# A change to a kernel

A Trainium2 kernel in raw Bass. Each change is traced through the code before it is run; then its result is given, and at the end why.

## The inputs

From the reference program:

~~~python
kernel_name = 'mk_seq_postln_d2_jaxref_r8_01b096'
~~~

The reference program's inputs, by name, type and shape:

~~~text
L0_attn_hidden: float32 [2, 1024, 128]
L0_attn_Wk: float32 [128, 128]
L0_attn_Wv: float32 [128, 128]
L0_attn_Wr: float32 [128, 128]
L0_attn_Wo: float32 [128, 128]
L0_attn_time_decay: float32 [128]
L0_attn_time_first: float32 [128]
L0_attn_time_mix_key: float32 [128]
L0_attn_time_mix_value: float32 [128]
L0_attn_time_mix_receptance: float32 [128]
L0_ffn_kernel: bfloat16 [128, 128]
L0_ffn_input_scale: float32 [1]
L0_ffn_kernel_scale: float32 [1]
L0_ffn_bias: bfloat16 [128]
L1_attn_W_in: float32 [512, 128]
L1_attn_conv_w: float32 [256, 4]
L1_attn_conv_b: float32 [256]
L1_attn_k_ssm: float32 [256, 512]
L1_attn_D_skip: float32 [256]
L1_attn_W_out: float32 [128, 256]
L1_ffn_w_r1: float32 [128, 32]
L1_ffn_b_r1: float32 [32]
L1_ffn_w_r2: float32 [32, 8]
L1_ffn_b_r2: float32 [8]
L1_ffn_w_h1: float32 [128, 32]
L1_ffn_b_h1: float32 [32]
L1_ffn_w_h2: float32 [32, 1]
L1_ffn_b_h2: float32 [1]
L1_ffn_expert_w1: float32 [8, 256, 64]
L1_ffn_expert_b1: float32 [8, 64]
L1_ffn_expert_w2: float32 [8, 64, 384]
L1_ffn_expert_b2: float32 [8, 384]
L1_ffn_w_s1: float32 [256, 64]
L1_ffn_b_s1: float32 [64]
L1_ffn_w_s2: float32 [64, 384]
L1_ffn_b_s2: float32 [384]
L1_ffn_shared_weight: float32 []
L1_ffn_w_f1: float32 [128, 256]
L1_ffn_b_f1: float32 [256]
L1_ffn_w_f2: float32 [256, 128]
L1_ffn_b_f2: float32 [128]
L1_ffn_integration_weight: float32 [128]
L1_ffn_mu: float32 [128]
~~~

## The kernel

This version passes the check below. Parts that the changes do not touch are left out, as marked.

~~~python
from contextlib import ExitStack
import numpy as np
import concourse.bass as bass
from concourse import mybir
ALU = mybir.AluOpType
ACT = mybir.ActivationFunctionType
F32 = mybir.dt.float32
BF16 = mybir.dt.bfloat16
U32 = mybir.dt.uint32
P = 128
BATCH = 2
SEQ = 1024
WIN = 256
CHUNKS = SEQ // WIN
TOK = BATCH * WIN
TILES = TOK // P
HALVES = WIN // P
INNER = 256
CC = INNER // P
TAPS = 4
# ... lines 21 to 24 left out
CTRL = 3 * P
ROUNDS = 2
RING = 4
# ... lines 28 to 36 left out
SLOTS = 3
RHID = 32
EPS = 1e-5
DT = 0.1
# ... lines 41 to 43 left out
V_MU, V_IW, V_BS2, V_BF2 = 14, 15, 16, 19
V_PM3 = 20
V_ALL = 23
# ... lines 47 to 60 left out
B_SIN, B_SK, B_SW, B_BH2 = range(4)
B_ALL = 4
C_ID, C_FWD = 0, P
# ... lines 64 to 90 left out
class Steps:
    def __init__(self, eng, sem):
        self.eng, self.sem, self.base, self.n = eng, sem, 0, 0
    def chunk(self, c, per):
        self.base, self.n, self.per = c * per, 0, per
    def go(self, ins):
        ins.then_inc(self.sem, 1)
        self.n += 1
    def wait(self):
        self.eng.wait_ge(self.sem, self.base + self.n)
    def link(self, ins):
        self.go(ins)
        self.wait()
    def end(self):
        assert self.n == self.per, (self.n, self.per)
def variance(dve, steps, y, scratch, var_ready, shift=None):
# ... lines 107 to 121 left out
        ins = dve.tensor_scalar(dst[:, j, :], y[:, j, :], mv[:, j, 0:1], rstd[:, j:j + 1], ALU.subtract, ALU.mult)
# ... lines 123 to 125 left out
def after(eng, sem, count):
    if not isinstance(count, int) or count > 0:
        eng.wait_ge(sem, count)
def two_layers(nc, x_tok, x_feat, vecs, bias8, rows, bcast, biasE, w_a, w_b, k_time, d_skip, w_c, w64, w32, const, consts, out):
    ds = bass.ds
    with ExitStack() as keep:
        def sb(name, shape, dt=F32, stack=keep):
            return stack.enter_context(nc.sbuf_tensor(name, shape, dt))
        def ps(name, shape, dt=F32, stack=keep):
            return stack.enter_context(nc.psum_tensor(name, shape, dt))
        def sem(name):
            return keep.enter_context(nc.semaphore(name))
        PIECES = BATCH + CC
        def project_time(pe, dst, n, h):
            if h == 0:
                pe.matmul(dst.rearrange("p (h c) -> p h c", h=HALVES), ones3, rowsplit[:, R_CONV:R_CONV + INNER].unsqueeze(1).to_broadcast([3, HALVES, INNER]),
                          start=True, stop=False)
            at = dst[:, h * INNER:(h + 1) * INNER]
            for tap in range(TAPS):
                ins = pe.matmul(at, h2w[:, n, h * P + tap:h * P + tap + P], wconv[:, tap, :], start=False, stop=(h == HALVES - 1 and tap == TAPS - 1))
            return ins
        def project_gate(pe, dst, n):
            return pe.matmul(dst.rearrange("p (b t) -> p b t", b=BATCH), wb[:, W_IN + INNER + (n - BATCH) * P:][:, 0:P],
                             h2w[:, :, TAPS - 1:TAPS - 1 + WIN], start=True, stop=True)
        def keep_piece(act, src, c, n):
            if n < BATCH:
                return act.activation(xtm[:, ds(c, 1), n * HALVES:(n + 1) * HALVES, :].rearrange("p a h c -> p (a h) c"),
                                      src.rearrange("p (h c) -> p h c", h=HALVES), ACT.Silu)
            return act.activation(zs[:, ds(c, 1), n - BATCH, :].rearrange("p a t -> p (a t)"), src, ACT.Silu)
        vec = sb("vec", [P, V_ALL])
        cst = sb("cst", [P, C_ALL])
        cstb = sb("cstb", [EXPERTS, S_ALL], BF16)
        bcs = sb("bcs", [P, B_ALL])
        ident = cst[:, C_ID:C_ID + P]
# ... lines 160 to 170 left out
        zs = sb("zs", [P, CHUNKS, CC, TOK])
        spec = sb("spec", [P, 2, 2, 2, INNER])
        SPN = BATCH * INNER
# ... lines 174 to 179 stand in the diff
        Z_ready = sem("Z_ready")
        inv_done = sem("inv_done")
# ... lines 182 to 188 left out
        bsteps = Steps(None, b_steps)
# ... lines 190 to 214 left out
        both = lambda a: a.rearrange("p r (b c) -> p r b c", b=BATCH)
# ... lines 216 to 218 left out
        def products_now(dve, c, e, banks, between=None):
            s = bsteps
            s.eng = dve
            xr, xi = wide(banks[0][:, :]), wide(banks[1][:, :])
            now, last = abc[:, c % 3, e, :, :], abc[:, (c - 1) % 3, e, :, :]
            dve.wait_ge(fwd_done, 2 * c + e + 1)
            if c == 0:
                s.go(dve.tensor_tensor(both(now), x2(xr), taps2(e, 0), ALU.mult))
            else:
                s.wait()
# ... lines 229 to 234 stand in the diff
                dve.tensor_tensor(wide(tt[:, 1, :]), xi, taps(e, 0, 0), ALU.mult).then_inc(prod_done, 1)
                dve.wait_ge(prod_done, 2 * c + e + 1)
                s.wait()
            if c == 0:
                dve.tensor_tensor(now[:, 0, :], now[:, 0, :], tt[:, 0, :], ALU.subtract).then_inc(Z_ready, 1)
                dve.tensor_tensor(now[:, 1, :], now[:, 1, :], tt[:, 1, :], ALU.add).then_inc(Z_ready, 1)
                dve.wait_ge(Z_ready, 2 * (e + 1))
# ... lines 242 to 250 stand in the diff
                dve.tensor_tensor(last[:, 0, :], now[:, 1, :], last[:, 0, :], ALU.add if e == 0 else ALU.subtract).then_inc(Z_ready, 1)
        def products_late(dve, c, e, banks):
            if c == CHUNKS - 1:
# ... lines 254 to 262 left out
            s.wait()
# ... lines 264 to 268 left out
        def gate(dve, c, cc, src):
            dve.wait_ge(inv_done, CC * c + cc + 1)
            dve.tensor_tensor(ys[:, cc, :], src[:, :], zs[:, c, cc, :], ALU.mult).then_inc(gate_done, 1)
# ... lines 272 to 287 left out
        with ExitStack() as st:
# ... lines 289 to 329 left out
            psk, psv, psr, pso, pst, psf, psp, psq = [ps(f"bankA{i}", [P, 512], F32, st) for i in range(8)]
            def round_fp8(steps, src, dst, tmp, r):
                eng = steps.eng
# ... lines 333 to 340 left out
            q_in = sem("q_in")
# ... lines 342 to 345 left out
            spec_kept = sem("spec_kept")
            decay_exp = sem("decay_exp")
            weights_mixed = sem("weights_mixed")
            columns_set = sem("columns_set")
# ... lines 350 to 354 left out
            conv_mixed = sem("conv_mixed")
# ... lines 356 to 381 left out
            window_placed = sem("window_placed")
# ... lines 383 to 390 stand in the diff
            def flat(ap3):
# ... lines 392 to 394 left out
            def valid(c):
                return not isinstance(c, int) or 0 <= c < CHUNKS
# ... lines 397 to 404 stand in the diff
                sp.dma_start(kbias[:, :], bias8[P:P + 1, :].rearrange("a n -> (a n)").partition_broadcast(P)).then_inc(q_in, 16)
                sp.dma_start(bcs[:, :], bcast[0:B_ALL].partition_broadcast(P)).then_inc(q_in, 16)
                sp.dma_start(bconv[:, :], bcast[B_ALL:B_ALL + TAPS * INNER].partition_broadcast(P)).then_inc(q_in, 16)
                sp.dma_start(hT[:, :, 1 + WIN:1 + SEQ], x_feat[:, :, WIN:SEQ]).then_inc(a_in, 16)
                sp.dma_start(wrh[:, :], w_c[:, 0:W_RH]).then_inc(c_in, 16)
                sp.dma_start(ws2[:, :], w64).then_inc(c_in, 16)
                sp.dma_start(w32s[:, :], w32).then_inc(c_in, 16)
                sp.dma_start(wout[:, :], w_b[:, W_OUT:W_B]).then_inc(wout_in, 16)
# ... lines 413 to 420 stand in the diff
                for part in range(3):
# ... lines 422 to 424 left out
                act.dma_start(wb[:, :], w_b[:, 0:W_OUT]).then_inc(b_in, 16)
# ... lines 426 to 436 stand in the diff
                        ins = act.activation(dst[:, j, :], y[:, j, :], ACT.Identity, scale=rstd[:, j:j + 1], bias=shift[:, j:j + 1])
                    ins.then_inc(ready, 1)
                def copy_key(c):
                    if valid(c):
                        act.wait_ge(k_done, c + 1)
                        after(act, dif_ready, c)
                        act.activation(ksb[:, :], psk[:, :], ACT.Copy).then_inc(k_copied, 1)
                def one(c):
                    if valid(c):
                        act.wait_ge(kvr_done, c + 1)
# ... lines 447 to 452 stand in the diff
                        scaled(y2, xall[:, (c - 2) * TILES:(c - 1) * TILES, :], norms[1], x2_ready)
                    if valid(c):
# ... lines 455 to 458 left out
                        act.activation(expo[:, 2, :], dif[:, :], ACT.Relu, scale=-1.0, bias=der[:, DTOP:DTOP + 1]).then_inc(relu_ready, 1)
                        act.wait_ge(relu_ready, c + 1)
                        act.activation(expo[:, 2, :], expo[:, 2, :], ACT.Exp, scale=-1.0, bias=der[:, DTOP:DTOP + 1]).then_inc(exp_out, 1)
                        copy_key(c + 1)
                    if valid(c - 2):
                        act.wait_ge(x2_turned, c - 1)
                        act.activation(h2T[:, :, ds((c - 2) * WIN + TAPS - 1, WIN)], pair(pst[:, :]), ACT.Copy).then_inc(h2_kept, 1)
                        act.wait_ge(h2_kept, c - 1)
                        after(act, piece_done, (c - 2) * PIECES)
                        act.activation(h2w[:, :, :], h2T[:, :, ds((c - 2) * WIN, TAPS - 1 + WIN)], ACT.Copy).then_inc(window_placed, 1)
                    if valid(c - 1):
                        act.wait_ge(rstd1, c)
                        after(act, y2_ready, c - 1)
                        scaled(pso[:, :].rearrange("p (j d) -> p j d", j=TILES), x1, norms[0], x1_ready)
                    if valid(c - 1):
                        act.wait_ge(x1_turned, c)
# ... lines 475 to 493 stand in the diff
                            pe.wait_ge(a_in, 16)
                        after(pe, k_copied, c)
                        pe.matmul(psk[:, :], wmix[:, 0, 0, :], cur(hT, c), start=True, stop=False)
                        pe.matmul(psk[:, :], wmix[:, 1, 0, :], prev(hT, c), start=False, stop=True).then_inc(k_done, 1)
                        after(pe, kv_copied, c)
                        for q, dst in ((1, psv), (2, psr)):
# ... lines 500 to 520 stand in the diff
                        for j in range(TILES):
                            ins = pe.transpose(pst[:, j * P:(j + 1) * P], xall[:, c * TILES + j, :], ident)
# ... lines 523 to 536 left out
                def one(c):
# ... lines 538 to 548 left out
                    if c == CHUNKS - 1:
                        pe.wait_ge(kv_copied, CHUNKS)
                        pe.wait_ge(piece_kept, BATCH)
# ... lines 552 to 570 stand in the diff
                        inverse_half(pe, 0, 0, psf)
# ... lines 572 to 585 stand in the diff
                            pe.wait_ge(taps_ready, 1)
                        for m in (2 * c, 2 * c + 1):
                            after(pe, spec_kept, m - 1)
# ... lines 589 to 593 left out
                pe.wait_ge(columns_set, 1)
# ... lines 595 to 602 stand in the diff
                pool.memset(mx[:, :, 0:1], -1e38)
                pool.memset(num[:, :, 0:1], 0.0)
# ... lines 605 to 610 stand in the diff
                    pool.tensor_tensor(shift[:, :], shift[:, :], rstd[:, :], ALU.mult).then_inc(ready, 1)
                def one(c):
                    if valid(c - 1):
                        pool.wait_ge(var1, c)
                        after(pool, x1_ready, c - 1)
                        factors(norms[0], rstd1)
                    if valid(c - 1):
                        pool.wait_ge(var2, c)
                        after(pool, x2_ready, c - 1)
                        factors(norms[1], rstd2)
                power = Steps(pool, power_steps)
                turns(pool, one)
# ... lines 623 to 630 stand in the diff
                for q in range(3):
                    for k, scale in enumerate((vec[:, V_MIX + q:V_MIX + q + 1], der[:, DOM + q:DOM + q + 1])):
                        dve.tensor_scalar(wmix[:, k, q, :], wa[:, q * P:(q + 1) * P], scale, None, ALU.mult).then_inc(weights_mixed, 1)
                dve.tensor_scalar(wa[:, W_O:W_O + P], wa[:, W_O:W_O + P], 0.5, None, ALU.mult).then_inc(weights_mixed, 1)
                def split(src, dst, masks, ready):
                    n, width = src.shape
                    for part in range(3):
                        s.link(dve.tensor_copy(parts[0:n, part, 0:width], src))
                        if part < 2:
                            s.link(dve.tensor_tensor(src, src, parts[0:n, part, 0:width], ALU.subtract))
                    s.link(dve.tensor_scalar(dst, parts[0:n, 0, 0:width], masks[0:n, 0:1], None, ALU.mult))
                    s.link(dve.scalar_tensor_tensor(dst, parts[0:n, 1, 0:width], masks[0:n, 1:2], dst, ALU.mult, ALU.add))
                    dve.scalar_tensor_tensor(dst, parts[0:n, 2, 0:width], masks[0:n, 2:3], dst, ALU.mult, ALU.add).then_inc(ready, 1)
                def linear_weights():
                    dve.wait_ge(q_in, 4 * 16)
# ... lines 646 to 683 left out
                def output_end(c):
                    rec.wait()
# ... lines 686 to 697 left out
                def residual_end(c):
# ... lines 699 to 701 left out
                    after(dve, x2_ready, c)
                    dve.wait_ge(x1_ready, c + 1)
                    dve.tensor_tensor(y2[:, :, :], x1[:, :, :], y2b[:, :, :], ALU.add).then_inc(y2_ready, 1)
# ... lines 705 to 710 stand in the diff
                    if c == 0:
                        linear_weights()
                    if valid(c - 1):
# ... lines 714 to 726 left out
                    if c == CHUNKS:
                        products(dve, 0, 0, (psk, psv))
                        rounded(c - 1)
                        split(bef[:, :], be2split[0:3 * EXPERTS, :], cst[:, C_PM:C_PM + 3], late_split)
# ... lines 731 to 740 stand in the diff
                dve.wait_ge(row_in, 16)
                split(rowf[:, :], rowsplit[:, :], vec[:, V_PM3:V_PM3 + 3], bias_split)
                dve.wait_ge(decay_exp, 1)
# ... lines 744 to 762 stand in the diff
            ranks = buf("ranks", [P, 2, TILES])
            lower = buf("lower", [P, TILES])
# ... lines 765 to 767 left out
            h = buf("h", [P, PAIRS, TOK])
            hsh = buf("hsh", [P, TOK])
# ... lines 770 to 796 stand in the diff
                def beta(j):
                    pair(j, BETA)
                    shared(j, BETA, GATE)
                def tail_around(j, fill):
                    for what in TAIL:
                        if what == "f2":
# ... lines 803 to 808 stand in the diff
                forward(1, 1)
                spread(0)
# ... lines 811 to 894 left out
            def numbers():
                table = {}
                def count(*key):
                    table[key] = len(table) + 1
                def spread(c):
                    for k in range(4):
                        count("spread", c, k)
                def pair(j, part, half=None):
                    count("ctl", j, 1, part, half)
                    count("ctl", j, 2, part, half)
                def shared(j, *some):
                    for part in some:
# ... lines 907 to 913 stand in the diff
                return N["ctl", j, slot, ALPHA if slot == 0 and JOBS[j][1] else GATE, None]
            def part_of(half):
                return slice(0, TOK) if half is None else slice(half * WIN, (half + 1) * WIN)
# ... lines 917 to 923 left out
                return (TILES_HM * j + k) % RING_HM
# ... lines 925 to 930 stand in the diff
                        continue
                    for b in range(BATCH):
                        sp.wait_ge(S["out_ready"], rounds_done(j) + 1 + (b if j == NJ - 1 else 0))
                        sp.dma_start(out[b, c * WIN:(c + 1) * WIN, :].rearrange("(h p) d -> p h d", p=P),
                                     xall[:, c * TILES + b * HALVES:c * TILES + (b + 1) * HALVES, :]).then_inc(S["out_sent"], 16)
# ... lines 936 to 941 stand in the diff
                def pow_last(k):
                    half = k - (CHUNKS - 1)
# ... lines 944 to 950 stand in the diff
                pow_long(3)
                for k in range(1, CHUNKS + 1):
# ... lines 953 to 958 stand in the diff
                    after(pe, S["kept"], n - RING)
                    return ring[n % RING]
                def turn(c):
# ... lines 962 to 965 left out
                    ins.then_inc(S["full"], 1)
                def route_hidden(c):
                    dst = bank(N["route", c])
                    pe.wait_ge(S["kept"], N["turn", c])
                    pe.matmul(dst[0:RHID, :], wrh[:, W_R1:W_R1 + RHID], x3T(c), start=True, stop=True).then_inc(S["full"], 1)
                def logits(c):
# ... lines 972 to 985 stand in the diff
                        for q in range(TILES):
                            if k < 2:
                                ins = pe.matmul(dst[:, q * P:(q + 1) * P], topb[c % 2][:, q, k:k + 1].to_broadcast([P, P]), identb[:, :], start=True, stop=True)
# ... lines 989 to 992 left out
                        ins.then_inc(S["full"], 1)
                    dst = bank(N["spread", c, 3])
                    pe.wait_ge(S["tg_ready"], c + 1)
                    for q in range(TILES):
                        ins = pe.matmul(dst[:, q * P:(q + 1) * P], tg[c % 2][:, q:q + 1].to_broadcast([P, P]), ident, start=True, stop=True)
                    ins.then_inc(S["full"], 1)
                def hidden(j, e):
                    c, rnd = JOBS[j]
                    if e == 0 and rnd == 1:
                        pe.wait_ge(S["refined"], state_job(c) + 1)
# ... lines 1003 to 1009 left out
                def pair(j, part, half=None):
# ... lines 1011 to 1028 left out
                def shared(j, *some):
# ... lines 1030 to 1034 left out
                def tail(j, what, half=None):
                    at = part_of(half)
                    dst = bank(N["tail", j, what, half])
                    if what == "f1a":
                        pe.wait_ge(S["xn_ready"], j + 1 + (half or 0))
# ... lines 1040 to 1044 left out
                    elif what == "f2":
                        pe.wait_ge(S["kept"], N["tail", j, "f1b", half])
                        pe.matmul(dst[:, at], wc[:, W_F2:W_F2 + P], hf[:, 0, at], start=True, stop=False)
                        ins = pe.matmul(dst[:, at], wc[:, W_F2 + P:W_F2 + 2 * P], hf[:, 1, at], start=False, stop=True)
                    else:
                        pe.wait_ge(S["kept"], N["tail", j, "h1", half])
                        ins = pe.matmul(dst[:, at], w32s[0:RHID, EXPERTS:EXPERTS + P], hh[:, at], start=True, stop=True)
                    ins.then_inc(S["full"], 1)
                def forward(c, e):
                    forward_half(pe, c, e, Xb)
                def inverse(c, cc):
                    if cc == 0:
                        pe.wait_ge(res_read, c)
                        inverses[0] += 1
# ... lines 1059 to 1067 stand in the diff
                        dst, tiles = Yb[1], range(TILES)
                        pe.wait_ge(gate_done, CC * inverses[0])
                        after(pe, S["out_ready"], turned_back[0])
                        turned_back[0] += 1
                    else:
                        dst, tiles = Xb[half], range(half * HALVES, (half + 1) * HALVES)
                        pe.wait_ge(prod_done, 2 * CHUNKS)
                    for q in tiles:
# ... lines 1076 to 1084 stand in the diff
                def turn(c):
                    src = bank(N["turn", c])
                    act.activation(x3T(c), src[:, :], ACT.Copy).then_inc(S["kept"], 1)
                def route_hidden(c):
                    src = bank(N["route", c])
                    act.activation(g1[0:RHID, :], src[0:RHID, :], ACT.Gelu, bias=vec[0:RHID, V_BR1:V_BR1 + 1]).then_inc(S["kept"], 1)
                def logits(c):
                    src = bank(N["logits", c])
                    after(act, S["picked"], c)
                    act.activation(lg[:, :, :].rearrange("p j e -> p (j e)"), src[:, 0:TILES * EXPERTS], ACT.Copy).then_inc(S["kept"], 1)
                def spread(c):
                    act.wait_ge(S["gap_ready"], c + 1)
                    act.activation(tg[c % 2][:, :], gap[c % 2][:, :], ACT.Tanh, scale=0.5).then_inc(S["tg_ready"], 1)
                    for k in range(2):
                        src = bank(N["spread", c, k])
                        act.activation(idx(c)[:, k, :], src[:, :], ACT.Copy).then_inc(S["kept"], 1)
                    if c >= 2:
# ... lines 1102 to 1108 stand in the diff
                    act.activation(cpair[:, 0, c % LIVE, :], src[:, :], ACT.Identity, scale=scal[:, HSW:HSW + 1], bias=scal[:, HSW:HSW + 1])
                    act.activation(cpair[:, 1, c % LIVE, :], src[:, :], ACT.Identity, scale=scal[:, NSW:NSW + 1], bias=scal[:, HSW:HSW + 1]).then_inc(S["kept"], 1)
                def hidden(j, e):
                    src = bank(N["hid", j, e])
                    if e == 0:
                        if j > 0:
                            act.wait_ge(S["full"], last_of(j - 1, 0))
                        act.activation(hsh[:, :], src[:, :], ACT.Gelu, bias=vec[:, V_BS1:V_BS1 + 1]).then_inc(S["kept"], 1)
                    else:
                        if e == 1:
                            after(act, S["hm_ready"], TILES_HM * j)
                        act.activation(h[:, e - 1, :], src[:, :], ACT.Gelu, bias=vec[:, V_BE1 + e - 1:V_BE1 + e]).then_inc(S["kept"], 1)
                def experts(j, slot, part, half=None):
# ... lines 1122 to 1128 left out
                    if part == BETA:
                        act.activation(sps[p][:, slot, :], src[:, :], ACT.Softplus).then_inc(S["kept"], 1)
# ... lines 1131 to 1133 left out
                def pair(j, part, half=None):
                    experts(j, 1, part, half)
                    experts(j, 2, part, half)
                def shared(j, *some):
                    p = j % 2
                    for part in some:
# ... lines 1140 to 1142 left out
                        if part == BETA:
                            act.activation(sps[p][:, 0, :], src[:, :], ACT.Softplus, bias=vec[:, V_BS2 + 1:V_BS2 + 2]).then_inc(S["kept"], 1)
                            act.activation(spare[:, j:j + 1], scal[0:1, 0:1], ACT.Gelu)
                        else:
                            dst = gts[p] if part == GATE else al
                            act.activation(dst[:, 0, :], src[:, :], ACT.Tanh, scale=0.5, bias=half[:, part:part + 1]).then_inc(S["kept"], 1)
                def tail(j, what, half=None):
                    at = part_of(half)
                    src = bank(N["tail", j, what, half])
                    if what in ("f1a", "f1b"):
                        q = int(what == "f1b")
                        act.activation(hf[:, q, at], src[:, at], ACT.Gelu, bias=vec[:, V_BF1 + q:V_BF1 + q + 1]).then_inc(S["kept"], 1)
                    elif what == "h1":
                        act.activation(hh[:, at], src[0:RHID, at], ACT.Gelu, bias=vec[0:RHID, V_BH1:V_BH1 + 1]).then_inc(S["kept"], 1)
                    elif what == "f2":
                        after(act, S["refined"], j)
# ... lines 1159 to 1170 stand in the diff
                    for q in range(TILES):
                        s.go(dve.max(top[:, q, :], lg[:, q, :]))
                    s.wait()
# ... lines 1174 to 1184 left out
                    dve.tensor_tensor(topb[c % 2][:, :, 1], ranks[:, 0, :], ranks[:, 1, :], ALU.min).then_inc(S["picked"], 1)
                    s.link(dve.tensor_tensor(lower[:, :], ranks[:, 0, :], ranks[:, 1, :], ALU.is_gt))
                    s.link(dve.tensor_scalar(lower[:, :], lower[:, :], 2.0, -1.0, ALU.mult, ALU.add))
                    dve.tensor_tensor(gap[c % 2][:, :], gap[c % 2][:, :], lower[:, :], ALU.mult).then_inc(S["gap_ready"], 1)
                def choices(c):
                    dve.wait_ge(S["kept"], N["spread", c, 2])
                    if c >= 2:
                        dve.wait_ge(S["full"], last_of(JOBS.index((c - 2, 1)), 2))
                    dve.tensor_scalar(ohT[:, c % 2, :], idxm[:, c % 2, :], cst[:, C_E24:C_E24 + 1], None, ALU.is_equal).then_inc(S["oh_ready"], 1)
# ... lines 1194 to 1218 left out
                def post_beta(j):
                    c, rnd = JOBS[j]
                    sp, gp = sps[j % 2], gts[j % 2]
# ... lines 1222 to 1235 left out
                def post_alpha(j):
                    sp, gp = sps[j % 2], gts[j % 2]
# ... lines 1238 to 1244 left out
                def post_alpha_slots(j):
                    sp, gp = sps[j % 2], gts[j % 2]
# ... lines 1247 to 1255 left out
                def post_gate(j, half=None):
                    sp, gp = sps[j % 2], gts[j % 2]
# ... lines 1258 to 1262 left out
                def post_last(j, half=None):
                    sp, gp = sps[j % 2], gts[j % 2]
# ... lines 1265 to 1269 left out
                    dve.scalar_tensor_tensor(xn[:, at], gp[:, 2, at], 0.5 * DT, gp[:, 1, at], ALU.mult, ALU.add).then_inc(S["xn_ready"], 1)
                def refine(j, half=None):
                    c, rnd = JOBS[j]
                    at = part_of(half)
                    dve.wait_ge(S["kept"], N["tail", j, "halt", half])
                    s.link(dve.scalar_tensor_tensor(f2e[:, at], hl[:, at], 1.0, f2e[:, at], ALU.add, ALU.mult))
                    if rnd == 0:
                        dve.tensor_tensor(xs(c), f2e[:, :], x3T(c), ALU.add).then_inc(S["refined"], 1)
                    else:
                        dve.tensor_tensor(base[:, at], f2e[:, at], base[:, at], ALU.add).then_inc(S["refined"], 1)
                def turned(j, half):
                    src = Yb[1] if half is None else Xb[half]
                    some = slice(0, TILES) if half is None else slice(half * HALVES, (half + 1) * HALVES)
# ... lines 1283 to 1287 left out
                def finish_stats(j, half=None):
                    k, y, dst, scratch = turned(j, half)
                    dve.wait_ge(S["y_turned"], k + 1)
                    variance(dve, s, y, scratch, S["c_var"])
                def finish_norm(j, half=None):
                    k, y, dst, scratch = turned(j, half)
                    dve.wait_ge(S["c_rstd"], k + 1)
                    normalise(dve, s, y, dst, scratch, S["out_ready"])
# ... lines 1296 to 1311 stand in the diff
                masks_late(0)
                products_now(dve, 1, 1, Xb)
# ... lines 1314 to 1443 left out
~~~

## The check

Each version is built for the chip and then run in the instruction-level simulator with its race detector on. The run must end, and the outputs must be finite and agree with the reference within bounds. A version can fail by a data race, a semaphore race, a deadlock, NaN or inf, wrong values, a read of memory that it has not written, or a refusal by the build. The simulator fills memory that was never written with NaN and refuses most reads of bytes that still belong to an earlier tile.

## Change 1, to the kernel above

~~~diff
--- before.py
+++ after.py
@@ -174,6 +174,12 @@
         abc = sb("abc", [P, 3, 2, 2, SPN])
         tt = sb("tt", [P, 2, SPN])
         ys = sb("ys", [P, CC, TOK])
+        scal = sb("scal", [P, 6])
+        half = sb("half", [P, CTRL // P])
+        iwh = sb("iwh", [P, 2])
+        identb = sb("identb", [P, P], BF16)
+        g1 = sb("g1", [RHID + 1, TOK])
+        TSW, SW, HSW, NSW, BH2, SWDT = range(6)
         normB = [sb(f"{n}B", [P, TILES, w] if w > 1 else [P, TILES]) for n, w in (("stats", 6), ("mv", 2), ("ve", 1), ("rstd", 1))]
         fwd_done = sem("fwd_done")
         prod_done = sem("prod_done")
@@ -229,6 +235,8 @@
                 s.link(dve.tensor_tensor(both(tt[:, :, :]), x2(xr), taps2(e, 0), ALU.mult))
                 s.link(dve.tensor_tensor(now, now, tt[:, :, :], ALU.add))
             s.go(dve.tensor_tensor(wide(tt[:, 0, :]), xi, taps(e, 0, 1), ALU.mult))
+            if between:
+                between()
             if c < CHUNKS - 1:
                 s.link(dve.tensor_tensor(wide(tt[:, 1, :]), xi, taps(e, 0, 0), ALU.mult))
             else:
@@ -242,9 +250,6 @@
             else:
                 s.go(dve.tensor_tensor(now[:, 0, :], now[:, 0, :], tt[:, 0, :], ALU.subtract))
                 s.link(dve.tensor_tensor(now[:, 1, :], now[:, 1, :], tt[:, 1, :], ALU.add))
-                if between:
-                    between()
-                    s.wait()
                 dve.wait_ge(Z_ready, 4 * c)
                 dve.wait_ge(inv_done, CC * c)
                 dve.tensor_tensor(last[:, 1, :], now[:, 0, :], last[:, 1, :], ALU.subtract if e == 0 else ALU.add).then_inc(Z_ready, 1)
@@ -383,8 +388,10 @@
             piece_done = sem("piece_done")
             piece_kept = sem("piece_kept")
             bias_split = sem("bias_split")
+            sw_tanh = sem("sw_tanh")
+            scal_set = sem("scal_set")
+            ident_cast = sem("ident_cast")
             late_split = sem("late_split")
-            block = st.enter_context(nc.Block())
             piecebank = (psp, psq)
             def pair(ap2):
                 return ap2.rearrange("p (b t) -> p b t", b=BATCH)
@@ -397,8 +404,7 @@
             def turns(eng, one, ahead=0):
                 for c in range(CHUNKS + 2):
                     one(c)
-            @block.sync
-            def _(sp):
+            def first_sp(sp):
                 sp.dma_start(vec[:, :], vecs).then_inc(vec_in, 16)
                 sp.dma_start(wa[:, :], w_a).then_inc(vec_in, 16)
                 sp.dma_start(k8[:, :], bias8[0:P, :]).then_inc(q_in, 16)
@@ -413,8 +419,12 @@
                 sp.wait_ge(wo_done, CHUNKS)
                 sp.wait_ge(spec_done, 4)
                 sp.dma_start(wc[:, :], w_c[:, W_RH:W_RH + W_C]).then_inc(c_in, 16)
-            @block.scalar
-            def _(act):
+            def pieces(act, c, some):
+                if valid(c):
+                    for n in some:
+                        act.wait_ge(piece_done, c * PIECES + n + 1)
+                        keep_piece(act, piecebank[n % 2][:, :], c, n).then_inc(piece_kept, 1)
+            def first_act(act):
                 act.dma_start(hT[:, :, 1:1 + WIN], x_feat[:, :, 0:WIN]).then_inc(first_in, 16)
                 act.dma_start(cstb[:, :], consts).then_inc(consts_in, 16)
                 act.dma_start(rowf[:, :], rows.partition_broadcast(3)).then_inc(row_in, 16)
@@ -426,11 +436,6 @@
                 act.dma_start(cst[:, :], const).then_inc(consts_in, 16)
                 act.wait_ge(vec_in, 2 * 16)
                 act.activation(der[:, DTD:DTD + 1], vec[:, V_TD:V_TD + 1], ACT.Exp).then_inc(decay_exp, 1)
-                def pieces(c, some):
-                    if valid(c):
-                        for n in some:
-                            act.wait_ge(piece_done, c * PIECES + n + 1)
-                            keep_piece(act, piecebank[n % 2][:, :], c, n).then_inc(piece_kept, 1)
                 def scaled(y, dst, scratch, ready):
                     stats, mv, ve, rstd, shift = scratch
                     for j in range(TILES):
@@ -447,6 +452,9 @@
                         after(act, rwkv_ready, c)
                         act.activation(vsb[:, :], psv[:, :], ACT.Copy)
                         act.activation(thr[:, :], psr[:, :], ACT.Tanh, scale=0.5).then_inc(kv_copied, 1)
+                        if c == CHUNKS - 1:
+                            act.wait_ge(q_in, 4 * 16)
+                            act.activation(scal[:, TSW:TSW + 1], bcs[:, B_SW:B_SW + 1], ACT.Tanh, scale=0.5).then_inc(sw_tanh, 1)
                         act.activation(der[:, DEXP:DEXP + 1], vec[:, V_TD:V_TD + 1], ACT.Exp)
                     if valid(c - 2):
                         act.wait_ge(rstd2, c - 1)
@@ -475,19 +483,33 @@
                         act.activation(xbf[:, :], pst[:, :], ACT.Copy).then_inc(xbf_ready, 1)
                         act.wait_ge(xbf_ready, c)
                         act.activation(q32[:, :], xbf[:, :], ACT.Identity, scale=der[:, DRI:DRI + 1]).then_inc(xs_ready, 1)
-                    pieces(c - 2, (0,))
+                    pieces(act, c - 2, (0,))
                     if valid(c - 1):
                         act.wait_ge(lin_done, c)
                         act.activation(flat(y1b[:, :, :]), psf[:, :], ACT.Identity, scale=der[:, DSS:DSS + 1]).then_inc(y1b_ready, 1)
-                    pieces(c - 2, (1, 2, 3))
+                    pieces(act, c - 2, (1, 2, 3) if c < CHUNKS + 1 else (1,))
                     if c < 2:
                         for m in (2 * c, 2 * c + 1):
                             act.wait_ge(spec_done, m + 1)
                             act.activation(spec[:, m % 2, m // 2, :, :], piecebank[m % 2][:, :].rearrange("p (d c) -> p d c", d=2), ACT.Copy).then_inc(spec_kept, 1)
                 copy_key(0)
                 turns(act, one)
-            @block.tensor
-            def _(pe):
+            def piece(pe, c, n, h=0):
+                if valid(c):
+                    if h == 0:
+                        if n == 0:
+                            pe.wait_ge(window_placed, c + 1)
+                            pe.wait_ge(bias_split, 1)
+                            pe.wait_ge(conv_mixed, TAPS)
+                            pe.wait_ge(spec_kept, 4)
+                        after(pe, piece_kept, c * PIECES + n - 1)
+                    if n >= BATCH:
+                        project_gate(pe, piecebank[n % 2][:, :], n).then_inc(piece_done, 1)
+                    else:
+                        ins = project_time(pe, piecebank[n % 2][:, :], n, h)
+                        if h == HALVES - 1:
+                            ins.then_inc(piece_done, 1)
+            def first_pe(pe):
                 def project(c):
                     if valid(c):
                         if c == 1:
@@ -500,21 +522,6 @@
                             pe.matmul(dst[:, :], wmix[:, 0, q, :], cur(hT, c), start=True, stop=False)
                             ins = pe.matmul(dst[:, :], wmix[:, 1, q, :], prev(hT, c), start=False, stop=True)
                         ins.then_inc(kvr_done, 1)
-                def piece(c, n, h=0):
-                    if valid(c):
-                        if h == 0:
-                            if n == 0:
-                                pe.wait_ge(window_placed, c + 1)
-                                pe.wait_ge(bias_split, 1)
-                                pe.wait_ge(conv_mixed, TAPS)
-                                pe.wait_ge(spec_kept, 4)
-                            after(pe, piece_kept, c * PIECES + n - 1)
-                        if n >= BATCH:
-                            project_gate(pe, piecebank[n % 2][:, :], n).then_inc(piece_done, 1)
-                        else:
-                            ins = project_time(pe, piecebank[n % 2][:, :], n, h)
-                            if h == HALVES - 1:
-                                ins.then_inc(piece_done, 1)
                 def turn2(c):
                     if valid(c):
                         pe.wait_ge(x2_ready, c + 1)
@@ -552,19 +559,19 @@
                         forward_half(pe, 0, 0, (psk, psv))
                     if c <= CHUNKS:
                         turn2(c - 2)
-                        piece(c - 2, 0, 0)
+                        piece(pe, c - 2, 0, 0)
                         turn1(c - 1)
-                        piece(c - 2, 0, 1)
+                        piece(pe, c - 2, 0, 1)
                         if c < CHUNKS:
-                            piece(c - 2, 1, 0)
+                            piece(pe, c - 2, 1, 0)
                             lin(c - 1)
                         else:
                             forward_half(pe, 0, 1, (psk, psv))
                             lin(c - 1)
-                            piece(c - 2, 1, 0)
-                        piece(c - 2, 1, 1)
-                        piece(c - 2, 2)
-                        piece(c - 2, 3)
+                            piece(pe, c - 2, 1, 0)
+                        piece(pe, c - 2, 1, 1)
+                        piece(pe, c - 2, 2)
+                        piece(pe, c - 2, 3)
                         if c == CHUNKS:
                             forward_half(pe, 1, 0, (psr, pso), 1)
                     else:
@@ -572,14 +579,12 @@
                         turn2(c - 2)
                         pe.wait_ge(prod_done, 2)
                         inverse_half(pe, 0, 1, psk)
-                        piece(c - 2, 0, 0)
-                        piece(c - 2, 0, 1)
+                        piece(pe, c - 2, 0, 0)
                         pe.wait_ge(wout_in, 16)
                         project_block(pe, 0, psv)
-                        piece(c - 2, 1, 0)
-                        piece(c - 2, 1, 1)
-                        piece(c - 2, 2)
-                        piece(c - 2, 3)
+                        piece(pe, c - 2, 0, 1)
+                        piece(pe, c - 2, 1, 0)
+                        piece(pe, c - 2, 1, 1)
                     if c < 2:
                         if c == 0:
                             pe.wait_ge(consts_in, 5 * 16)
@@ -595,8 +600,7 @@
                 pe.wait_ge(weights_mixed, 6)
                 project(0)
                 turns(pe, one, ahead=1)
-            @block.gpsimd
-            def _(pool):
+            def first_pool(pool):
                 pool.memset(hT[:, :, 0:1], 0.0).then_inc(columns_set, 1)
                 pool.memset(neghalf[:, :], -0.5)
                 pool.memset(der[:, DTOP:DTOP + 1], RATIO_TOP)
@@ -605,6 +609,8 @@
                 pool.memset(den[:, :, 0:1], 0.0)
                 pool.memset(h2T[:, :, 0:TAPS - 1], 0.0).then_inc(columns_set, 1)
                 pool.wait_ge(columns_set, 2)
+                pool.memset(g1[RHID:RHID + 1, :], 1.0).then_inc(columns_set, 1)
+                pool.wait_ge(columns_set, 3)
                 def factors(scratch, ready):
                     stats, mv, ve, rstd, shift = scratch
                     power.link(pool.tensor_tensor(rstd[:, :], ve[:, :], neghalf[:, :], ALU.pow))
@@ -623,8 +629,7 @@
                 pool.wait_ge(b_var, 1)
                 pool.tensor_tensor(normB[3][:, :], normB[2][:, :], neghalf[:, :], ALU.pow).then_inc(b_rstd, 1)
             REC, MID, END = 6, 13, 10
-            @block.vector
-            def _(dve):
+            def first_dve(dve):
                 s = Steps(dve, setup)
                 dve.wait_ge(vec_in, 2 * 16)
                 s.link(dve.tensor_scalar(der[:, DOM:DOM + 3], vec[:, V_MIX:V_MIX + 3], -1.0, 1.0, ALU.mult, ALU.add))
@@ -705,6 +710,18 @@
                     dve.wait_ge(y2_ready, c + 1)
                     variance(dve, end, y2, norms[1][0:4], var2, norms[1][4])
                     end.end()
+                def scalars():
+                    bsteps.eng = dve
+                    dve.tensor_copy(identb[:, :], ident).then_inc(ident_cast, 1)
+                    bsteps.go(dve.tensor_scalar(half[:, :], vec[:, V_BS2:V_BS2 + 3], 0.5, None, ALU.mult))
+                    bsteps.link(dve.tensor_scalar(iwh[:, 0:1], vec[:, V_IW:V_IW + 1], 0.5, None, ALU.mult))
+                    bsteps.go(dve.tensor_tensor(iwh[:, 1:2], vec[:, V_BF2:V_BF2 + 1], iwh[:, 0:1], ALU.mult))
+                    bsteps.go(dve.tensor_scalar(scal[:, BH2:BH2 + 1], bcs[:, B_BH2:B_BH2 + 1], 0.5, None, ALU.mult))
+                    dve.wait_ge(sw_tanh, 1)
+                    bsteps.go(dve.tensor_scalar(scal[:, SW:SW + 1], scal[:, TSW:TSW + 1], 0.5, 0.5, ALU.mult, ALU.add))
+                    bsteps.go(dve.tensor_scalar(scal[:, HSW:HSW + 1], scal[:, TSW:TSW + 1], -0.25, 0.25, ALU.mult, ALU.add))
+                    bsteps.go(dve.tensor_scalar(scal[:, SWDT:SWDT + 1], scal[:, TSW:TSW + 1], 0.25 * DT, 0.25 * DT, ALU.mult, ALU.add))
+                    dve.tensor_scalar(scal[:, NSW:NSW + 1], scal[:, TSW:TSW + 1], 0.25, -0.25, ALU.mult, ALU.add).then_inc(scal_set, 1)
                 def one(c):
                     if valid(c):
                         maxima(c)
@@ -731,10 +748,9 @@
                         residual_end(c - 1)
                         products(dve, 0, 1, (psk, psv))
                     if c == CHUNKS + 1:
-                        def gates():
-                            gate(dve, 0, 0, psf)
-                            gate(dve, 0, 1, psk)
-                        products_now(dve, 1, 0, (psr, pso), gates)
+                        gate(dve, 0, 0, psf)
+                        products_now(dve, 1, 0, (psr, pso), lambda: gate(dve, 0, 1, psk))
+                        scalars()
                         residual(dve, 0, psv)
                         long_norm(dve, 0)
                         products_late(dve, 1, 0, (psr, pso))
@@ -744,19 +760,19 @@
                 s.link(dve.tensor_scalar(der[:, DTD:DTD + 1], der[:, DTD:DTD + 1], -1.0, None, ALU.mult))
                 dve.wait_ge(columns_set, 2)
                 turns(dve, one)
-        TSW, SW, HSW, NSW, BH2, SWDT = range(6)
         with ExitStack() as s2:
             buf = lambda name, shape, dt=F32: s2.enter_context(nc.sbuf_tensor(name, shape, dt))
             twice = lambda name, shape, dt=F32: [buf(f"{name}{p}", shape, dt) for p in range(2)]
-            scal = buf("scal", [P, 6])
-            half = buf("half", [P, CTRL // P])
-            iwh = buf("iwh", [P, 2])
-            identb = buf("identb", [P, P], BF16)
+            al = buf("al", [P, SLOTS, TOK])
+            base = buf("base", [P, TOK])
+            dmx = buf("dmx", [P, TOK])
+            hf = buf("hf", [P, 2, TOK])
+            f2e = buf("f2e", [P, TOK])
+            hl = buf("hl", [P, TOK])
             spare = buf("spare", [1, NJ])
             cpair = buf("cpair", [P, 2, LIVE, TOK])
             ohT = buf("ohT", [P, 2, TOK], BF16)
             idxm = buf("idxm", [P, 2, TOK], BF16)
-            g1 = buf("g1", [RHID + 1, TOK])
             lg = buf("lg", [P, TILES, EXPERTS])
             top = buf("top", [P, TILES, 8])
             won = buf("won", [P, 2, TILES, EXPERTS])
@@ -770,27 +786,24 @@
             hm = buf("hm", [P, RING_HM, TOK])
             sps = twice("sps", [P, SLOTS, TOK])
             gts = twice("gts", [P, SLOTS, TOK])
-            al = buf("al", [P, SLOTS, TOK])
-            base = buf("base", [P, TOK])
-            dmx = buf("dmx", [P, TOK])
             xn = buf("xn", [P, TOK])
-            hf = buf("hf", [P, 2, TOK])
             hh = buf("hh", [RHID, TOK])
-            f2e = buf("f2e", [P, TOK])
-            hl = buf("hl", [P, TOK])
             normC = [buf(f"{n}C", [P, TILES, w] if w > 1 else [P, TILES]) for n, w in (("stats", 6), ("mv", 2), ("ve", 1), ("rstd", 1))]
             x3T = lambda c: xtm[:, c, 0:2, :].rearrange("p a t -> p (a t)")
             idx = lambda c: xtm[:, c, 2:4, :].rearrange("p a t -> p (a t)").bitcast(BF16).rearrange("p (k t) -> p k t", k=2)
             xs = lambda c: zs[:, c, 0, :]
             vs = lambda c: zs[:, c, 1, :]
-            Xb = [s2.enter_context(nc.psum_tensor(f"specbank{i}", [P, 512], F32)) for i in range(2)]
-            Yb = [s2.enter_context(nc.psum_tensor(f"timebank{i}", [P, 512], F32)) for i in range(2)]
-            ring = [s2.enter_context(nc.psum_tensor(f"ring{i}", [P, 512], F32)) for i in range(RING)]
+            psum = lambda name: s2.enter_context(nc.psum_tensor(name, [P, 512], F32))
+            ring3, ring0 = psum("ring3"), psum("ring0")
+            Xb = [psum(f"specbank{i}") for i in range(2)]
+            ring1, ring2 = psum("ring1"), psum("ring2")
+            Yb = [psum(f"timebank{i}") for i in range(2)]
+            ring = [ring0, ring1, ring2, ring3]
             S = {n: sem("m_" + n) for n in (
-                "scal_set sw_tanh ident_cast picked gap_ready tg_ready full kept hm_ready xn_ready "
-                "refined y_turned c_var c_rstd out_ready out_sent oh_ready biases_doubled one_set steps").split()}
+                "picked gap_ready tg_ready full kept hm_ready xn_ready "
+                "refined y_turned c_var c_rstd out_ready out_sent oh_ready biases_doubled steps").split()}
             block = s2.enter_context(nc.Block())
-            def order(turn, route_hidden, logits, spread, hidden, pair, shared, tail, forward, inverse, project_out, turn_back):
+            def order(turn, route_hidden, logits, spread, hidden, pair, shared, tail, last_pieces, forward, inverse, project_out, turn_back):
                 def hiddens(j, lo=0, hi=HU):
                     for e in range(lo, hi):
                         hidden(j, e)
@@ -803,6 +816,7 @@
                             fill()
                         tail(j, what)
                 turn(0)
+                last_pieces()
                 route_hidden(0)
                 hiddens(0)
                 logits(0)
@@ -907,7 +921,7 @@
                         count("ctl", j, 0, part, None)
                 skip = lambda *key: None
                 order(lambda c: count("turn", c), lambda c: count("route", c), lambda c: count("logits", c), spread, lambda j, e: count("hid", j, e),
-                      pair, shared, lambda j, what, half=None: count("tail", j, what, half), skip, skip, skip, skip)
+                      pair, shared, lambda j, what, half=None: count("tail", j, what, half), skip, skip, skip, skip, skip)
                 return table
             N = numbers()
             def last_of(j, slot):
@@ -925,6 +939,8 @@
             MIXED = PAIRS - 1
             @block.sync
             def _(sp):
+                first_sp(sp)
+                sp.wait_ge(late_split, 1)
                 sp.dma_start(be2split[HID:HID + 3 * EXPERTS, :], be2split[0:3 * EXPERTS, :]).then_inc(S["biases_doubled"], 16)
                 for j, (c, rnd) in enumerate(JOBS):
                     if rnd == 0:
@@ -936,6 +952,7 @@
                 sp.wait_ge(S["out_sent"], CHUNKS * BATCH * 16)
             @block.gpsimd
             def _(pool):
+                first_pool(pool)
                 def pow_long(c):
                     pool.wait_ge(b_var, c + 1)
                     pool.tensor_tensor(normB[3][:, :], normB[2][:, :], neghalf[:, :], ALU.pow).then_inc(b_rstd, 1)
@@ -944,7 +961,6 @@
                     at = slice(0, TILES) if half < 0 else slice(half * HALVES, (half + 1) * HALVES)
                     pool.wait_ge(S["c_var"], k + 1)
                     pool.tensor_tensor(normC[3][:, at], normC[2][:, at], neghalf[:, at], ALU.pow).then_inc(S["c_rstd"], 1)
-                pool.memset(g1[RHID:RHID + 1, :], 1.0).then_inc(S["one_set"], 1)
                 pow_long(1)
                 pow_long(2)
                 pow_last(0)
@@ -953,6 +969,7 @@
                     pow_last(k)
             @block.tensor
             def _(pe):
+                first_pe(pe)
                 turned_back = [0]
                 inverses = [1]
                 def bank(n):
@@ -972,14 +989,14 @@
                     dst = bank(N["logits", c])
                     pe.wait_ge(S["kept"], N["route", c])
                     if c == 0:
-                        pe.wait_ge(S["one_set"], 1)
+                        pe.wait_ge(columns_set, 3)
                     for q in range(TILES):
                         at = dst[:, q * EXPERTS:(q + 1) * EXPERTS]
                         ins = pe.matmul(at, g1[:, q * P:(q + 1) * P], w32s[:, 0:EXPERTS], start=True, stop=True)
                     ins.then_inc(S["full"], 1)
                 def spread(c):
                     if c == 0:
-                        pe.wait_ge(S["ident_cast"], 1)
+                        pe.wait_ge(ident_cast, 1)
                     pe.wait_ge(S["picked"], c + 1)
                     for k in range(3):
                         dst = bank(N["spread", c, k])
@@ -1059,9 +1076,14 @@
                     else:
                         pe.wait_ge(gate_done, CC * c)
                         after(pe, S["out_ready"], turned_back[0])
+                    if c == 1 and cc == 0:
+                        pe.wait_ge(piece_kept, CHUNKS * PIECES)
                     inverse_half(pe, c, cc, Yb[cc])
                 def project_out(c):
                     project_block(pe, c, Yb[0])
+                def last_pieces():
+                    piece(pe, CHUNKS - 1, 2)
+                    piece(pe, CHUNKS - 1, 3)
                 def turn_back(j, half=None):
                     pe.wait_ge(S["refined"], j + 1 + (half or 0))
                     if half is None:
@@ -1076,9 +1098,10 @@
                         ins = pe.transpose(dst[:, q * P:(q + 1) * P], base[:, q * P:(q + 1) * P], ident)
                     ins.then_inc(S["y_turned"], 1)
                 pe.wait_ge(c_in, 4 * 16)
-                order(turn, route_hidden, logits, spread, hidden, pair, shared, tail, forward, inverse, project_out, turn_back)
+                order(turn, route_hidden, logits, spread, hidden, pair, shared, tail, last_pieces, forward, inverse, project_out, turn_back)
             @block.scalar
             def _(act):
+                first_act(act)
                 def bank(n):
                     act.wait_ge(S["full"], n)
                     return ring[n % RING]
@@ -1102,7 +1125,7 @@
                         act.wait_ge(S["hm_ready"], TILES_HM * JOBS.index((c - 2, 1)) + 1)
                     src = bank(N["spread", c, 2])
                     act.activation(idxm[:, c % 2, :], src[:, :], ACT.Copy).then_inc(S["kept"], 1)
-                    act.wait_ge(S["scal_set"], 1)
+                    act.wait_ge(scal_set, 1)
                     if c >= LIVE:
                         act.wait_ge(S["xn_ready"], JOBS.index((c - LIVE, 1)) + 1)
                     src = bank(N["spread", c, 3])
@@ -1159,12 +1182,13 @@
                         act.activation(f2e[:, at], src[:, at], ACT.Identity, scale=iwh[:, 0:1], bias=iwh[:, 1:2]).then_inc(S["kept"], 1)
                     else:
                         act.activation(hl[:, at], src[:, at], ACT.Tanh, scale=0.5, bias=scal[:, BH2:BH2 + 1]).then_inc(S["kept"], 1)
+                def last_pieces():
+                    pieces(act, CHUNKS - 1, (2, 3))
                 skip = lambda *key: None
-                act.activation(scal[:, TSW:TSW + 1], bcs[:, B_SW:B_SW + 1], ACT.Tanh, scale=0.5).then_inc(S["sw_tanh"], 1)
-                act.wait_ge(S["scal_set"], 1)
-                order(turn, route_hidden, logits, spread, hidden, pair, shared, tail, skip, skip, skip, skip)
+                order(turn, route_hidden, logits, spread, hidden, pair, shared, tail, last_pieces, skip, skip, skip, skip)
             @block.vector
             def _(dve):
+                first_dve(dve)
                 s = Steps(dve, S["steps"])
                 def pick(c):
                     dve.wait_ge(S["kept"], N["logits", c])
@@ -1296,16 +1320,6 @@
                 def finish(j):
                     finish_stats(j)
                     finish_norm(j)
-                dve.tensor_copy(identb[:, :], ident).then_inc(S["ident_cast"], 1)
-                s.go(dve.tensor_scalar(half[:, :], vec[:, V_BS2:V_BS2 + 3], 0.5, None, ALU.mult))
-                s.link(dve.tensor_scalar(iwh[:, 0:1], vec[:, V_IW:V_IW + 1], 0.5, None, ALU.mult))
-                s.go(dve.tensor_tensor(iwh[:, 1:2], vec[:, V_BF2:V_BF2 + 1], iwh[:, 0:1], ALU.mult))
-                s.go(dve.tensor_scalar(scal[:, BH2:BH2 + 1], bcs[:, B_BH2:B_BH2 + 1], 0.5, None, ALU.mult))
-                dve.wait_ge(S["sw_tanh"], 1)
-                s.go(dve.tensor_scalar(scal[:, SW:SW + 1], scal[:, TSW:TSW + 1], 0.5, 0.5, ALU.mult, ALU.add))
-                s.go(dve.tensor_scalar(scal[:, HSW:HSW + 1], scal[:, TSW:TSW + 1], -0.25, 0.25, ALU.mult, ALU.add))
-                s.go(dve.tensor_scalar(scal[:, SWDT:SWDT + 1], scal[:, TSW:TSW + 1], 0.25 * DT, 0.25 * DT, ALU.mult, ALU.add))
-                dve.tensor_scalar(scal[:, NSW:NSW + 1], scal[:, TSW:TSW + 1], 0.25, -0.25, ALU.mult, ALU.add).then_inc(S["scal_set"], 1)
                 pick(0)
                 choices(0)
                 masks_early(0)
~~~

### Trace

1. Hunks in diff order.
 - `scal`, `half`, `iwh`, `identb`, `g1` move to the long-lived stack.
 - `products_now` calls `between` earlier and drops the `s.wait()` after it.
 - New semaphores `sw_tanh`, `scal_set`, `ident_cast` replace their `S` entries, and the first `nc.Block()` goes.
 - The engine bodies become `first_sp`, `first_act`, `first_pe`, `first_pool`, `first_dve`. `pieces` and `piece` are hoisted with an engine argument.
 - Scalar gets the `TSW` tanh at c = 3, and keeps only piece 1 as its second group at c = 5.
 - PE splits piece 0 of chunk 3 around `project_block`, and drops pieces 2 and 3 there.
 - Pool sets row 32 of `g1`, with `columns_set` reaching 3. Vector gets `scalars()` and separate gates.
 - Stage-two buffers are reordered; PSUM becomes ring3, ring0, Xb, ring1, ring2, Yb.
 - `order` takes `last_pieces`. SP waits `late_split`. `inverse` waits `piece_kept`. The old scalar setup is removed.

2. Loss of the block boundary. Stage-two SBUF buffers lie over stage-one ones. Can one be written too early? After its first part PE runs `turn(0)`, `last_pieces()`, `route_hidden(0)`, `hiddens(0)`. Scalar's first stage-two outputs are `x3T(0)` in `xtm`, then `zs`, then `g1`, all long-lived. Its first aliased write is `hsh`, behind `act.wait_ge(S["full"], n)` with n = 3. The Trainium skill (tensor engine) says matmuls start and complete in program order, so PE's reads of `h2w` and `wb` have ended by then. Vector's first aliased writes are in `pick(0)`, behind `S["kept"]` at the logits number. Pool's first write to a stage-two buffer is `normC`, behind `c_var`. SP writes only `be2split`. This part closes.

3. Stage-one work of Vector against `hsh`. `turn(0)` transposes the result of `long_norm(dve, 0)`, whose wait lies in left-out lines 962-965. After `long_norm` Vector does only `products_late(1, 0)`, on `abc`, `tt`, `spec` and banks, all outside the aliased SBUF. Loads end before use: PE runs `pe.wait_ge(c_in, 4 * 16)` before `order`, and `wout_in` is waited. Nothing is found in the printed lines.

4. PSUM, bank by bank, if addresses follow allocation order: psk = ring3, psv = ring0, psr/pso = Xb, pst = ring1, psf = ring2, psp/psq = Yb. Numbers start at `len(table) + 1` = 1, so turn(0) uses ring1, route(0) ring2, hid(0,0) ring3, hid(0,1) ring0.
 - ring1 = pst: its last reader is Scalar's `h2T` copy. `piece(3, 0)` waits `window_placed` 4, which follows `act.wait_ge(h2_kept, c - 1)`. Closed.
 - ring2 = psf and ring3 = psk: read by gates (0,0) and (0,1). Projection of chunk 0 consumes `ys`, so PE must have seen both gates; that wait is inside the left-out `project_block`.
 - ring0 = psv: read by `residual(dve, 0, psv)`, ahead of `long_norm` and hence of `turn(0)`.

5. Xb = psr, pso. Does `forward(1, 1)` overwrite spectra that `products_late(1, 0, (psr, pso))` still reads? The guard is in the left-out `forward_half`. The same helper must already hold `forward(2, 0)` back from products (1,1) in one pair of banks, and (0,1) from (0,0) in psk and psv. The printed lines show no exception for (1,1), so no fault is shown.

6. Yb = psp, psq. PIECES = 4, CHUNKS = 4. At chunk 3 piece 0 waits `piece_kept` 11, piece 1 waits 12, piece 2 waits 13, piece 3 waits 14. Scalar keeps piece 0 (13) and piece 1 (14) at c = 5, then 15 and 16 in `last_pieces`. `inverse(1, 0)` waits 16 before writing Yb[0], and Yb[1] follows on the same queue. Can this lock? Scalar reaches its `last_pieces` after `turn(0)`, and PE issues those pieces straight after its own `turn(0)`. No cycle.

7. Piece 0 is open in psp while `project_block` starts a group in psv. The Trainium skill (PSUM) limits the clearing by `first_mm` to the bank written, so the open sum survives. `project_time` with h = 1 then adds with `start=False` and increments `piece_done` once. `h2w` is not rewritten after c = 5, so the late gate pieces read the right window.

8. The `zs` and `xtm` of chunk 3 for later readers. PE waits `piece_kept` 14 before piece 3, ahead of any `forward(3, e)`; gates of chunk 3 follow inverses that come after the wait for 16. Both ordered.

9. `products_now(1, 0)` waits. Gate (0,0) needs `inv_done` 1; gate (0,1) needs 2, and PE issues `inverse_half(0, 1, psk)` after `prod_done` 2, supplied by the chunk 0 products. Fwd 3 was issued at c = 4. The moved gate sits between the `tt[0]` product and the linked `tt[1]` product, whose link waits for all steps. The later `now[:, 1, :]` link precedes the `last` operations, so the removed `s.wait()` protects nothing left over. `inv_done` 2 is still waited.

10. Scalars. `bcs` is covered by `act.wait_ge(q_in, 4 * 16)`, matching the 4 of `linear_weights`. Vector waits `sw_tanh` 1, given at c = 3, so nothing waits in a circle. `iwh[:, 1:2]` reads `iwh[:, 0:1]` after a link. Vector's later reads of `SW` and `SWDT` need order behind these writes, such as a wait on `bsteps`; `products_late(1, 0)` has `s.wait()` in its printed body, if that `s` is `bsteps`.

11. Scalar lost its initial `scal_set` wait. Does it read `half`, `iwh` or `scal` earlier? In `order` the calls are turn, last_pieces, route_hidden, hiddens, logits, forward, spread. `spread(0)` waits `scal_set` before `cpair`, and the tail and control readers follow. Closed by that line. `identb` is guarded on PE by `ident_cast`.

12. `columns_set`: two increments, pool wait 2, the `g1` memset gives 3. Vector's wait for 2 cannot be met by the third, because Pool issues it only after seeing 2. PE waits 3 before logits. `be2split`: SP waits `late_split`, raised by the last operation of the split.

13. Names bind late. `first_act` uses the outer `pair(ap2)`; the later `pair` functions are inside engine bodies or `numbers`, so the outer one stays. `order` has 13 parameters: `numbers` gives eight plus five skips, Scalar nine plus four, PE thirteen. Outer names rebound in stage two, such as `base` or `h`, appear in no printed stage-one body as outer names.

14. Space: about 2.3 KiB per partition moves to the long-lived stack, raising the stage-one total; that total cannot be formed from the printed lines. Stage two keeps its sum.

15. Weighing. No certain fault appears. The riskiest accesses are `forward(1, 1)` into psr/pso, whose guard is unseen, and the late inverse into psp, closed by `pe.wait_ge(piece_kept, CHUNKS * PIECES)`. Aliased SBUF is held by the `S["full"]` wait ahead of `hsh`. The forecast is a pass, with residual risk of a race in the left-out helpers.

Verdict before the run: it passes the check (chance of passing: 75 in 100).

### Result

The version passed the check. It also gave the right result on a Trainium2 chip.

## Why change 1 passed

A near version failed with a data race:

~~~text
RaceCondition: Serialization hazard (Pool instruction with Q7 core 2 writing SBUF partitions 32-47 then Pool instruction with Q7 core 0 writing SBUF partitions 32-47): the earlier instruction is Pool instruction #10 and engine Pool is only synchronized with Pool instructions through #4 when the current instruction issues; two Q7 cores both reading, or both writing, the same 16 SBUF partitions at the same time can corrupt data and hang the Pool engine (seen on trn2 hardware). Make the Pool engine wait for the earlier instruction's completion before it issues the current one.
Earlier instruction:
I-92 :  PL Memset out=[dt.float32@den_set:[[2050, 128], [1025, 2]]] mode=Const constant=0 
[cut]
~~~

From that version to this one:

~~~diff
--- before.py
+++ after.py
@@ -608,7 +608,8 @@
                 pool.memset(num[:, :, 0:1], 0.0)
                 pool.memset(den[:, :, 0:1], 0.0)
-                pool.memset(g1[RHID:RHID + 1, :], 1.0)
                 pool.memset(h2T[:, :, 0:TAPS - 1], 0.0).then_inc(columns_set, 1)
                 pool.wait_ge(columns_set, 2)
+                pool.memset(g1[RHID:RHID + 1, :], 1.0).then_inc(columns_set, 1)
+                pool.wait_ge(columns_set, 3)
                 def factors(scratch, ready):
                     stats, mv, ve, rstd, shift = scratch
@@ -989,5 +990,5 @@
                     pe.wait_ge(S["kept"], N["route", c])
                     if c == 0:
-                        pe.wait_ge(columns_set, 2)
+                        pe.wait_ge(columns_set, 3)
                     for q in range(TILES):
                         at = dst[:, q * EXPERTS:(q + 1) * EXPERTS]
~~~

The place where the near version broke was the `g1` memset that moved into Pool's opening run. It starts at `RHID`, partition 32. The Q7 cores are counted from the operand's start partition, so its core 0 serves partitions 32-47, which core 2 writes in a memset that starts at partition 0.

In the near version `pool.memset(g1[RHID:RHID + 1, :], 1.0)` came directly after the `den` memset. The message names `den_set` over 128 partitions as the earlier instruction, with core 2 on 32-47 and then core 0 on 32-47. The later instruction is cut, but it must be this `g1` memset: of the Pool instructions between `den` and the wait for `columns_set`, it alone starts at partition 32, and the `h2T` memset starts at 0. Pool was synchronized only through #4, while `den` was #10.

The passing version puts `pool.wait_ge(columns_set, 2)` before `g1`. The second increment comes from the `h2T` memset, issued after `den`. Each core works through its instructions in turn, so that completion covers `den` too. The new `pool.wait_ge(columns_set, 3)` then keeps later Pool work that starts at partition 0, such as `rstd` in `factors`, behind `g1`.

PE's wait rises to 3 because `g1` now gives the third increment. The rule comes from the message. The Trainium skill (GPSIMD Engine Reference) supports it: consecutive Pool instructions are not a barrier between Q7 cores. The chip result is stated for the passing version; none is given for the near version.

The trace in hindsight. The forecast was right.

The pass is only partly explained. Step 12 comes nearest: it counts `columns_set` to 3 and settles the waits of Vector and PE. It never asks why Pool must wait around a memset that starts at partition 32, which is the hazard the near version met. Step 15 ranks `forward(1, 1)` and the late inverse as riskiest and leaves this place out.

Steps 3, 4, 5 and 10 leaned on left-out lines or helpers: the wait in `turn`, `project_block`, `forward_half` and the `s` of `products_late`. Step 14 could not form the stage-one total. The result settles these for the check: no race was reported and the space was enough. It does not show which unseen line does the guarding.

To carry over. When a Pool memset starting at a partition other than 0 is moved among Pool instructions starting at 0, map each one's cores from its own start partition and check for a completion wait both before and after it.
